# A change to a kernel

A Trainium2 kernel in raw Bass. Each change is traced through the code before it is run; then its result is given, and at the end why.

## The kernel

This version passes the check below. Parts that the changes do not touch are left out, as marked.

~~~python
from contextlib import ExitStack
import concourse.bass as bass
from concourse import mybir
F32 = mybir.dt.float32
F32R = mybir.dt.float32r
BF16 = mybir.dt.bfloat16
F16 = mybir.dt.float16
U32 = mybir.dt.uint32
I32 = mybir.dt.int32
ALU = mybir.AluOpType
ACT = mybir.ActivationFunctionType
AX = mybir.AxisListType
ds = bass.ds
P = 128
PLAIN_WORDS = 20480
SPLIT_WORDS = 29696
# ... lines 17 to 19 left out
def moe_attention_layer(nc, x, wq_t, wk_t, wv_t, wo_t, bq, bk, bv, bo, gate_t, beta,
                        gate_w, up_w, down_w, sh_gate, sh_up, sh_down, out):
    B, S, D = x.shape
    E = gate_w.shape[0]
    M = gate_w.shape[2]
    KD = D // P
    MC = M // P
    T = S // P
    NT = B * T
    H = 16
# ... lines 30 to 44 left out
    xn_d = nc.dram_tensor("xn_d", (B * S, D), F32).ap()
# ... lines 46 to 50 left out
    with ctx:
        def sb(name, shape, dt):
            return ctx.enter_context(nc.sbuf_tensor(name, shape, dt))
        def sem(name):
            return ctx.enter_context(nc.semaphore(name))
        psum = ctx.enter_context(nc.psum_tensor("psum", [P, 8, 512], F32))
# ... lines 57 to 71 left out
        split_take = layout(split_arena, SPLIT_WORDS)
        ident = sb("ident", [P, P], F32)
        before = sb("before", [P, P], BF16)
# ... lines 75 to 94 left out
        def hold(eng, semaphore, value):
            eng.wait_ge(semaphore, value)
            eng.sem_inc(s_passed, 1)
        def after(eng, semaphore, value):
            if not (isinstance(value, int) and value <= 0):
                eng.wait_ge(semaphore, value)
        def hold_after(eng, semaphore, value):
            if not (isinstance(value, int) and value <= 0):
                hold(eng, semaphore, value)
        def is_first(b):
            return isinstance(b, int) and b == 0
        def projected(eng):
            eng.drain().then_inc(s_proj, 1)
            eng.wait_ge(s_proj, 4)
        PASSES = ((0, 0), (0, 1), (1, 0))
        def split_products(pe, out, chunks, begins=True, ends=True):
            for c, (lhs_t, rhs) in enumerate(chunks):
                for k, (p, q) in enumerate(PASSES):
                    last = pe.matmul(out, lhs_t(p), rhs(q), start=(begins and c == 0 and k == 0),
                                     stop=(ends and c == len(chunks) - 1 and k == 2),
                                     skip_group_check=not (begins and ends))
            return last
# ... lines 117 to 144 left out
        both = plain_take(T, 2, E)
# ... lines 146 to 157 left out
        earlier = plain_take(E)
# ... lines 159 to 176 left out
        split_take = layout(split_arena, SPLIT_WORDS)
        split_take(2, KD, D)
        wqk = split_take(2, 2, KD, D)
        wvg = split_take(2, KD, L)
        p_xt = split_take(ROW_SLOTS, 2, KD, S)
        p_qk = split_take(2, 2, 2, KD, S)
        member = sb("member", [P, T, E], BF16)
        stats = sb("stats", [P, 2, 2 * T, 6], F32)
        part = sb("part", [P, 10, 2 * T], F32)
# ... lines 186 to 249 left out
        def over_turns(turn):
            for t in range(-2, B + 2):
                turn(t, t % ROW_SLOTS, t // ROW_SLOTS)
        def at(t, r, q, k):
            b = t + k
            if isinstance(b, int) and not 0 <= b < B:
# ... lines 256 to 259 left out
        def store_qk(sp, b, v, which=(0, 1)):
            for k in which:
                dram = (q_d, k_d)[k]
                sp.wait_ge(p_lo, 4 * b + 2 * k + 6)
                for part in range(2):
                    sp.dma_start(dram[ds(b, 1), :, part if k == 0 else 1 - part, :].rearrange(
                        "o (m p) s -> p (o m) s", p=P), p_qk[:, v, k, part, :, :].bitcast(F32)
                        ).then_inc(p_qst[v], 16)
        def p_sync(sp):
            def load(b, u):
                sp.dma_start(p_x[:, u, :, :], xf[ds(b * S, S), :].rearrange("(a p) d -> p a d", p=P)
# ... lines 271 to 286 left out
            def turn(t, r, q):
                b, u, n = at(t, r, q, 4)
                if b is not None and t >= 0:
                    sp.wait_ge(p_xnr, t + 1)
                    load(b, u)
                b, u, n = at(t, r, q, -2)
                if b is not None and b < B - 1:
                    store_qk(sp, b, u % 2)
                b, u, n = at(t, r, q, 0)
                if b is not None:
                    v = u % 2
                    sp.wait_ge(p_vb, T * b + T)
                    sp.dma_start(v_d[ds(b, 1), :, :, :].rearrange("o p a c -> p (o a c)"),
                                 p_v[:, v, :, :].rearrange("p a c -> p (a c)")).then_inc(p_vst[v], 16)
            over_turns(turn)
# ... lines 302 to 353 left out
        def p_tensor(pe):
            def turn_rows(b, v):
                pe.wait_ge(p_xnr, b + 1)
                after(pe, p_xlo, b)
                after(pe, p_rd, b - 2)
                after(pe, p_or, b - 2)
                for c in range(KD):
                    for a in range(T):
                        last = pe.transpose(psum[:, c, a * P:(a + 1) * P],
                                            p_xn[:, v, a, c * P:(c + 1) * P], ident[:, :])
                last.then_inc(p_tr, 1)
            def queries_or_keys(b, v, k, chunks=range(KD)):
                for m in chunks:
                    pe.wait_ge(p_lo, 4 * b + 2 * k + m + 1)
                    split_products(pe, psum[:, 2 + 2 * k + m, :], [
                        (lambda part, c=c: wqk[:, part, k, c, m * P:(m + 1) * P],
                         lambda part, c=c: p_xt[:, v, part, c, :]) for c in range(KD)]).then_inc(p_mm, 1)
            def values_and_logits(b, v):
                pe.wait_ge(p_xlo, b + 1)
                for a in range(T):
                    after(pe, p_vb, T * b + a - 1)
                    out = psum[:, 6 + a % 2, 0:L]
                    split_products(pe, out, [
                        (lambda part, c=c: p_xt[:, v, part, c, a * P:(a + 1) * P],
                         lambda part, c=c: wvg[:, part, c, :]) for c in range(KD)]).then_inc(p_vm, 1)
            def prefix(b):
                pe.wait_ge(p_mb, b + 1)
                pe.wait_ge(p_xlo, min(b + 3, B) if isinstance(b, int) else b + 3)
# ... lines 382 to 403 left out
            def list_runs():
                pe.wait_ge(p_rs, RUN_STEPS)
                for n, (first, second) in enumerate(((own_f, own_f), (unit_id[:, 0:1], unit_id[:, 1:2]))):
                    at = 128 + 64 * n
                    pe.matmul(psum[0:1, 0, at:at + NLIST], first[0:NBLK, :], in_list[0:NBLK, 0:NLIST],
# ... lines 409 to 412 left out
            def turn(t, r, q):
                old_b, old_u, _ = at(t, r, q, -2)
                done_b, _, _ = at(t, r, q, -1)
                b, u, _ = at(t, r, q, 0)
                next_b, next_u, _ = at(t, r, q, 1)
                if t == B + 1:
                    rank_blocks()
                if old_b is not None:
                    queries_or_keys(old_b, old_u, 0)
                if next_b is not None:
                    turn_rows(next_b, next_u % 2)
                elif done_b is not None and b is None:
                    prefix(done_b)
                if t == B + 1:
                    list_runs()
                    queries_or_keys(old_b, old_u, 1, (0,))
                    tokens_to_slots(old_b, old_u % 2)
                    queries_or_keys(old_b, old_u, 1, (1,))
                    return
                if old_b is not None:
                    queries_or_keys(old_b, old_u, 1)
                if b is not None:
                    if isinstance(b, int) and b == 0:
                        pe.wait_ge(s_wlo, 3)
                    values_and_logits(b, u)
                    if done_b is not None:
                        prefix(done_b)
                if old_b is not None:
                    tokens_to_slots(old_b, old_u % 2)
            pe.sem_inc(p_om, 2)
            pe.wait_ge(s_const, 6)
            over_turns(turn)
# ... lines 445 to 450 left out
        def p_scalar(act):
            def root(g):
                w = len(GROUPS[g]) * T
                act.wait_ge(p_ln, LN * g + 3)
                act.activation(part[:, 9, 0:w], part[:, 4, 0:w], ACT.Sqrt, bias=eps[:, 0:1]).then_inc(p_root, 1)
            def normalise(b, u, n):
# ... lines 457 to 459 left out
                after(act, p_xst[v], 16 * pairs(u, n))
                after(act, p_tr, b - 1)
# ... lines 462 to 467 left out
                act.dma_start(xn_d[ds(b * S, S), :].rearrange("(a p) d -> p a d", p=P),
                              p_xn[:, v, :, :]).then_inc(p_xst[v], 16)
            def rows_hi(b, u):
                act.wait_ge(p_tr, b + 1)
                for c in range(KD):
                    act.activation(p_xt[:, u, 0, c, :], psum[:, c, :], ACT.Identity,
                                   accum_out=xsum[:, c, ds(b, 1)]).then_inc(p_xhi, 1)
            def proj_hi(b, u, n, k):
                v = u % 2
                if k == 0:
                    after(act, p_qst[v], 64 * pairs(u, n))
# ... lines 479 to 482 left out
            def mark_column(b, u, n):
                done, a = (2 * T - MARKED) * b + n - MARKED, b % FOUR * T + n // 2
                act.wait_ge(p_ps, 6 * b + 4)
                after(act, p_ch, done if b == B - 1 and n == MARKED else done - 1)
# ... lines 487 to 489 left out
                after(act, p_om, b + 1)
                act.activation(in_col[:, u % 2, n, :], apart[:, n % 2, :], ACT.Relu, bias=within[:, a:a + 1],
                               scale=within_neg[:, a:a + 1]).then_inc(p_ch, 1)
            def values_out(b, u, n, tiles):
                v = u % 2
                if tiles[0] == 0:
                    after(act, p_vst[v], 16 * pairs(u, n))
                    after(act, p_at, b - 1)
                for a in tiles:
                    act.wait_ge(p_vm, T * b + a + 1)
                    act.copy(p_v[:, v, a, :], psum[:, 6 + a % 2, 0:L]).then_inc(p_vb, 1)
            def turn(t, r, q):
                now, later, next_, old = (at(t, r, q, k) for k in (0, 2, 1, -2))
                if t == B + 1:
                    for n in range(MARKED, 2 * T):
                        mark_column(old[0], old[1], n)
                if old[0] is not None:
                    if isinstance(t, int) and t == 2:
                        act.wait_ge(s_small, 64)
                    proj_hi(*old, 0)
                if begins_group(t) is not None:
                    root(begins_group(t))
                if next_[0] is not None:
                    rows_hi(next_[0], next_[1])
                if old[0] is not None:
                    proj_hi(*old, 1)
                for a in range(T):
                    if now[0] is not None:
                        values_out(*now, (a,))
                    if old[0] is not None and t < B + 1 and a > 0 and MARKED + a - 1 < 2 * T:
                        mark_column(old[0], old[1], MARKED + a - 1)
                if later[0] is not None:
                    normalise(*later)
                if isinstance(t, int) and t == -2:
                    act.wait_ge(s_wqk, 32)
                    for n in range(2):
                        act.copy(wqk[:, 0, n, :, :].rearrange("p k n -> p (k n)"), wqk_raw[:, n, :]).then_inc(s_whi, 1)
                    act.wait_ge(s_wvg, 32)
                    act.copy(wvg[:, 0, :, :], wvg_raw[:, :, :]).then_inc(s_whi, 1)
            act.wait_ge(s_const, 1)
            over_turns(turn)
        def p_vector(dve):
# ... lines 532 to 545 left out
            def variance(g):
# ... lines 547 to 550 left out
                dve.tensor_tensor(part[:, 0, 0:w], m0, m1, ALU.add)
                dve.tensor_tensor(part[:, 1, 0:w], m0, m1, ALU.subtract)
                then(dve.tensor_tensor(part[:, 2, 0:w], q0, q1, ALU.add))
                dve.tensor_scalar(mean[:, 0:w], part[:, 0, 0:w], 0.5, None, ALU.mult)
                then(dve.scalar_tensor_tensor(out=part[:, 3, 0:w], in0=part[:, 1, 0:w], scalar=0.25,
                                              in1=part[:, 1, 0:w], op0=ALU.mult, op1=ALU.mult))
                then(dve.scalar_tensor_tensor(out=part[:, 4, 0:w], in0=part[:, 2, 0:w], scalar=1.0 / D,
                                              in1=part[:, 3, 0:w], op0=ALU.mult, op1=ALU.add))
            def inverse_root(g):
# ... lines 560 to 562 left out
                raw = part[:, 5, 0:w]
                dve.wait_ge(p_root, g + 1)
                then(dve.reciprocal(raw, part[:, 9, 0:w]))
                then(dve.scalar_tensor_tensor(out=part[:, 6, 0:w], in0=part[:, 4, 0:w], scalar=EPS,
                                              in1=raw, op0=ALU.add, op1=ALU.mult))
                then(dve.tensor_tensor(part[:, 7, 0:w], part[:, 6, 0:w], raw, ALU.mult))
                then(dve.tensor_scalar(part[:, 8, 0:w], part[:, 7, 0:w], -0.5, 1.5, ALU.mult, ALU.add))
                if g >= 2:
                    dve.wait_ge(p_xnr, GROUPS[g - 2][-1] + 1)
                then(dve.tensor_tensor(rstd[:, s, 0:w], part[:, 8, 0:w], raw, ALU.mult))
# ... lines 573 to 575 left out
            def choose(b, u):
                logits = p_v[:, u % 2, :, D:L]
                then, k = chain(p_rt, RT, b)
                if isinstance(b, int) and b == 0:
# ... lines 580 to 597 left out
                then(dve.tensor_reduce(coef[:, ds(b * T, T), :], both[:, :, :, :], AX.X, ALU.add))
                assert k[0] == 14
            def allot(b):
# ... lines 601 to 604 left out
                upto = passed[:, ds(b + 1, 1), :].rearrange("p o e -> p (o e)")
# ... lines 606 to 627 left out
                dve.tensor_copy(slot[:, ds(b * T, T), :], slot_f[:, :, :]).then_inc(p_at, 1)
            def rows_lo(b, u):
                for c in range(KD):
                    dve.wait_ge(p_xhi, 2 * b + c + 1)
                    last = dve.tensor_tensor(p_xt[:, u, 1, c, :], psum[:, c, :],
                                             p_xt[:, u, 0, c, :].bitcast(F32), ALU.subtract)
                last.then_inc(p_xlo, 1)
# ... lines 635 to 641 left out
            def token_places(b):
# ... lines 643 to 650 left out
                if g > 0 and b % FOUR == FOUR - 1:
                    dve.wait_ge(p_or, b + 2)
                    dve.tensor_scalar(order_t[:, :], here, 1.0, float(FOUR * S * g), ALU.min, ALU.mult)
# ... lines 654 to 756 left out
            def turn(t, r, q):
                ahead, later, next_, done, old = (at(t, r, q, k) for k in (3, 2, 1, -1, -2))
                if t <= 0:
                    statistics(*later)
                if t >= 0 and ahead[0] is not None:
                    statistics(*ahead)
                if begins_group(t) is not None:
                    variance(begins_group(t))
                if done[0] is not None:
                    choose(done[0], done[1])
                if begins_group(t) is not None:
                    inverse_root(begins_group(t))
                if isinstance(t, int) and t == -2:
                    first_state()
                    split_weights()
                if next_[0] is not None:
                    rows_lo(next_[0], next_[1])
                if isinstance(t, int) and t == B:
                    allot(done[0])
                if t == B + 1:
                    run_places()
                    last_columns()
                    run_list()
                    proj_lo(old[0], old[1], 0)
                    token_places(old[0])
                    order_known()
                    proj_lo(old[0], old[1], 1)
                    return
                if old[0] is not None:
                    proj_lo(old[0], old[1], 0)
                    proj_lo(old[0], old[1], 1)
                if done[0] is not None and not (isinstance(t, int) and t == B):
                    allot(done[0])
                if t == B:
                    block_use()
                if old[0] is not None:
                    token_places(old[0])
            dve.sem_inc(p_lo, 2 * KD)
            dve.sem_inc(p_or, 1)
            over_turns(turn)
        split_take = layout(split_arena, SPLIT_WORDS)
        split_take(2, KD, D)
        c_w = split_take(2, 2, 3, 1024)
        c_xt = split_take(2, 2, KD, S)
        c_h = split_take(2, 2, MC, S)
        b_k = split_take(G, 2, S)
        plain_take = layout(plain_arena, PLAIN_WORDS)
        c_x = plain_take(T, D)
        c_sg = plain_take(2, S)
        c_y = plain_take(2, T, D)
        c_hf = plain_take(2, S)
# ... lines 808 to 818 left out
        b_wlo = sem("b_shared_lo")
# ... lines 820 to 840 left out
        def gate_up(pe, m, out, w, xt):
            for n in range(2):
                last = split_products(pe, out(m, n), [
                    (lambda part, c=c: w(part, n, c * M + m * P, P), lambda part, c=c: xt(part, c))
                    for c in range(KD)])
            return last
        def down(pe, m, tiles, h, w):
            for a in range(tiles):
                for k, (p, q) in enumerate(PASSES):
                    last = pe.matmul(psum[:, 6 + a // 2, (a % 2) * D:(a % 2 + 1) * D],
                                     h(p, m, a), w(q, 2, m * D, D),
                                     start=(m == 0 and k == 0 and a % 2 == 0), stop=(m == MC - 1 and k == 2),
                                     skip_group_check=True)
            return last
        def is_last(i):
            return isinstance(i, int) and i == ROUNDS
# ... lines 857 to 871 left out
        def over_runs(eng, body):
            with eng.Fori(0, ROUNDS - 1) as i:
# ... lines 874 to 876 left out
                body(ROUNDS - 1, k)
            body(ROUNDS, 0)
# ... lines 879 to 888 stand in the diff
        b_y = plain_take(2, T, D)
        b_sg = plain_take(S)
        b_gg = plain_take(S)
        b_hf = plain_take(2, S)
# ... lines 893 to 895 left out
        b_u = plain_take(2, S)
        b_uc = plain_take(2, S)
        b_zb = plain_take(2, S)
# ... lines 899 to 902 left out
        b_vt = sb("b_vt", [P, KD], F32)
        b_cf = sb("b_cf", [P, T, 2], F32)
# ... lines 905 to 910 stand in the diff
                at = 64 * par
                for k, (dram, tile) in enumerate(((q_d, b_q), (k_d, b_k))):
                    rows = dram[ds(b, 1), g * 64:(g + 1) * 64, :, :].rearrange(
# ... lines 914 to 917 left out
        def c_sync(sp):
            def weights(e, n):
                for k, w in enumerate((gate_w, up_w, down_w)):
# ... lines 921 to 926 left out
                    sp.dma_start(c_raw[:, k, :].rearrange("p (k n) -> p k n", n=rowsz),
                                 w[ds(e, 1), :, :].rearrange("o (k p) n -> p (o k) n", p=P)).then_inc(c_ldw[k], 16)
# ... lines 929 to 938 left out
            def zero_bare():
# ... lines 940 to 942 left out
                for n in range(NBARE):
                    unit = sp.value_load(sched[0:1, 1, NRUN + n:NRUN + n + 1], min_val=0, max_val=2 * NBLK - 1)
                    sp.dma_start(y_d[ds(HALF * unit, HALF), :].rearrange("(a p) d -> p a d", p=P),
                                 c_zeros[:, :].unsqueeze(1).to_broadcast([P, T // 2, D])).then_inc(c_bare, 16)
            def body(i, k):
                if is_last(i):
# ... lines 949 to 951 left out
                    sp.wait_ge(b_kz, 1)
# ... lines 953 to 958 stand in the diff
                weights(sp.value_load(sched[0:1, 0, ds(place, 1)], min_val=0, max_val=E - 1), n)
                if isinstance(i, int) and k == 2:
                    zero_bare()
                if isinstance(i, int) and k == 3:
                    load_shared()
            over_runs(sp, body)
        def c_gpsimd(pool):
            def gather(i, k):
                n, wide, place, _ = run(i, k)
                v, tiles = k % 2, (T if wide else T // 2)
                unit = pool.value_load(sched[0:1, 1, ds(place, 1)], min_val=0, max_val=2 * NBLK - (2 if wide else 1))
                pool.tensor_copy(run_ix[:, v, 0:tiles], order[:, ds(2 * unit, tiles)]).then_inc(c_ix, 1)
                hold(pool, c_ix, n + 1)
                for a in range(tiles):
                    pool.indirect_dma_start(c_x[:, a, :], None, xn_d,
# ... lines 974 to 996 left out
            def body(i, k):
# ... lines 998 to 1002 left out
                if not (isinstance(n, int) and n == NRUN - 2):
# ... lines 1004 to 1009 left out
        def c_tensor(pe):
            def turn(wide):
                tiles = T if wide else T // 2
                for c in range(KD):
                    for a in range(tiles):
                        last = pe.transpose(psum[:, 4 + c, a * P:(a + 1) * P],
                                            c_x[:, a, c * P:(c + 1) * P], ident[:, :])
                last.then_inc(c_tr, 1)
            pe.wait_ge(c_ldx, 16 * T)
            turn(True)
            def body(i, k):
# ... lines 1021 to 1023 left out
                w = lambda part, n, at, cols: c_w[:, u, part, n, at:at + cols]
                pe.wait_ge(c_xlo, n + 1)
                pe.wait_ge(c_wlo, 2 * n + 2)
                for m in range(MC):
# ... lines 1028 to 1031 left out
                    gate_up(pe, m, lambda m, n: product(m, n, wide), w,
                            lambda part, c: c_xt[:, u, part, c, 0:cols]).then_inc(c_gu, 1)
                if not is_last(i):
                    _, wide_next, _, gathered = run(i, k + 1)
                    pe.wait_ge(c_ldx, 16 * gathered + 16 * (T if wide_next else T // 2))
                    turn(wide_next)
                pe.wait_ge(c_yc, 2 * n + 2)
                pe.wait_ge(c_dlo, n + 1)
                for m in range(MC):
                    pe.wait_ge(c_hlo, 4 * n + m + 3)
                    last = down(pe, m, tiles, lambda part, m, a: c_h[:, u, part, m, a * P:(a + 1) * P], w)
                last.then_inc(c_dn, 1)
            over_runs(pe, body)
        def c_scalar(act):
            def w_hi(v, piece, n):
                act.wait_ge(c_ldw[piece], 16 * n + 16)
                act.copy(c_w[:, v, 0, piece, :], c_raw[:, piece, :]).then_inc(c_whi, 1)
            def x_hi(v, n, wide):
                cols = S if wide else S // 2
                act.wait_ge(c_tr, n + 1)
                for c in range(KD):
                    act.copy(c_xt[:, v, 0, c, 0:cols], psum[:, 4 + c, 0:cols]).then_inc(c_xhi, 1)
# ... lines 1054 to 1067 left out
            act.copy(wo[:, 0, :, :], wo_raw[:, :, :]).then_inc(s_whi, 1)
            def body(i, k):
# ... lines 1070 to 1073 left out
                def hid_hi(m):
                    act.wait_ge(c_mul, 4 * n + m + 3)
                    act.copy(c_h[:, u, 0, m, 0:cols], c_hf[:, m % 2, 0:cols]).then_inc(c_hhi, 1)
                for m in range(MC):
# ... lines 1078 to 1087 left out
                hid_hi(MC - 1)
# ... lines 1089 to 1092 left out
                if isinstance(i, int) and i == ROUNDS - 1 and k == 2:
                    act.wait_ge(c_bare, 16 * NBARE)
                unit = act.value_load(sched[0:1, 1, ds(place, 1)], min_val=0, max_val=2 * NBLK - (2 if wide else 1))
                act.wait_ge(c_yc, 2 * n + 4)
                act.dma_start(y_d[ds(HALF * unit, tiles * P), :].rearrange("(a p) d -> p a d", p=P),
# ... lines 1098 to 1101 left out
        def c_vector(dve):
# ... lines 1103 to 1106 left out
            def x_lo(v, n, wide):
                cols = S if wide else S // 2
# ... lines 1109 to 1113 left out
            def shared_lo(j):
                dve.wait_ge(b_whi, j + 1)
                dve.scalar_tensor_tensor(out=b_w[:, 1, j, :], in0=b_raw[:, j, :], scalar=(0.5 if j == 2 else 1.0),
                                         in1=b_w[:, 0, j, :].bitcast(F32),
                                         op0=ALU.mult, op1=ALU.subtract).then_inc(b_wlo, 1)
# ... lines 1119 to 1125 left out
            dve.tensor_scalar(bv_col[:, :], bv_col[:, :], 1.0 + S * ATTN_EPS, None, ALU.mult).then_inc(p_bvs, 1)
# ... lines 1127 to 1131 left out
            def body(i, k):
# ... lines 1133 to 1140 left out
                for m in range(MC):
# ... lines 1142 to 1151 left out
                hid_lo(MC - 1)
# ... lines 1153 to 1156 left out
                for h in range(tiles // 2):
                    dve.tensor_copy(c_y[:, u, 2 * h:2 * h + 2, :].rearrange("p a d -> p (a d)"),
# ... lines 1159 to 1170 stand in the diff
        b_up = sem("b_up")
        b_silu = sem("b_silu")
        b_gt = sem("b_gate_factor")
        b_mul = sem("b_hidden")
        b_hhi = sem("b_hidden_hi")
# ... lines 1176 to 1180 left out
        b_nlo = sem("b_maxima_lo")
# ... lines 1182 to 1185 left out
        b_ue = sem("b_sums_copied")
# ... lines 1187 to 1200 left out
        b_f = sem("b_routed_added")
        b_fin = sem("b_result_half_ready")
        b_st = sem("b_result_stored")
# ... lines 1204 to 1215 stand in the diff
            b = t + (h - lag) // H
            return (b, (h - lag) % H) if valid(b) else (None, None)
        def due_group(t, h, lag):
            b, r = due(t, h, lag)
            return (b, r // 4) if r is not None and r % 4 == 0 else (None, None)
        def due_chunk(t, h, lag):
# ... lines 1222 to 1235 stand in the diff
                hold_after(sp, b_vc, 4 * b + g - 1)
                sp.dma_start(b_vd[:, s, :, :], v_d[ds(b, 1), :, :, g * 64:(g + 1) * 64].rearrange(
# ... lines 1238 to 1240 left out
                sp.dma_start(rz_d[c, :, :].rearrange("h (k s) -> (h k) s", s=64), b_rz[0:64, c, :]).then_inc(b_rs, 16)
            def spread_reciprocal(b, c):
# ... lines 1243 to 1249 stand in the diff
                        store_reciprocal(b, c)
                    b, c = due_chunk(t, h, LAG_SP)
                    if b is not None:
                        spread_reciprocal(b, c)
                    if h in (3, 7) and valid(t):
                        load_qk(sp, t, (h + 5) // 4)
                    if h in (11, 15) and valid(t + 1):
                        load_qk(sp, t + 1, h // 15)
# ... lines 1258 to 1267 stand in the diff
                                     ).then_inc(b_ldo, 16)
            turns(sp, turn)
        def b_gpsimd(pool):
# ... lines 1271 to 1282 left out
                pool.tensor_tensor(b_uc[:, c, :], b_uc[:, c, :], b_zb[:, c, :], ALU.mult).then_inc(b_uz, 1)
            def context_lo(b, c):
# ... lines 1285 to 1293 stand in the diff
                if k == 0:
                    pool.wait_ge(b_f, 6 * b) if not is_first(b) else None
# ... lines 1296 to 1303 left out
            def add_routed(b, half, n):
                v = b_o[:, 2 * half:2 * half + 2, :]
# ... lines 1306 to 1312 stand in the diff
                        zero_masked(b, r // 4, r % 4 // 2)
                    b, c = due_chunk(t, h, LAG_N)
                    if b is not None:
                        normalise(b, c)
# ... lines 1317 to 1325 stand in the diff
                        gather(t - 1, h - 4)
                    if h in (12, 14) and valid(t - 1):
                        add_bias(t - 1, (h - 12) // 2)
            pool.wait_ge(c_dlo, NRUN)
            pool.wait_ge(b_wlo, 3)
# ... lines 1331 to 1333 left out
            turns(pool, turn)
        def b_tensor(pe):
            def scores(b, r):
# ... lines 1337 to 1339 left out
                for par in range(2):
                    rows = slice(64 * par, 64 * par + 48)
                    after(pe, b_mx, 32 * b + 2 * r + par - 1)
# ... lines 1343 to 1348 left out
                    last.then_inc(b_s, 1)
            def turn_maxima(b, g):
# ... lines 1351 to 1357 stand in the diff
                if r % 4 == 0:
                    pe.wait_ge(b_ldm[g % 2], 16 * (2 * b + g // 2) + 16)
                    pe.wait_ge(b_ldl[g % 2], 16 * (2 * b + g // 2) + 16)
                after(pe, b_ex, 32 * b + 2 * r)
# ... lines 1362 to 1371 left out
            def values(b, g):
                s = g % 2
                if is_first(b) and g == 0:
                    pe.wait_ge(b_zeroed, 2)
                pe.wait_ge(b_vc, 4 * b + g + 1)
# ... lines 1377 to 1383 stand in the diff
                        last = pe.matmul(psum[32 * r:32 * r + 32, 4, j * P:(j + n) * P],
                                         b_v[:, s, j, DH * r:DH * (r + 1), :].rearrange("p d w -> p (d w)"),
                                         b_pt[:, s, r, 2 * j:2 * j + n, :],
                                         start=(j == 0), stop=(j == T - 1), skip_group_check=True)
                last.then_inc(b_pv, 1)
# ... lines 1389 to 1397 stand in the diff
                last.then_inc(b_tr, 1)
            def gate_or_up(b, m, n):
# ... lines 1400 to 1410 stand in the diff
                    (lambda part, c=c: b_w[:, part, n, c * M + m * P:c * M + (m + 1) * P],
                     lambda part, c=c: b_xt[:, part, c, :]) for c in range(KD)]).then_inc(b_gu if n == 0 else b_up, 1)
# ... lines 1413 to 1427 stand in the diff
                out = psum[:, 7 - a // 2, (a % 2) * D:(a % 2 + 1) * D]
                if a == 0:
                    pe.wait_ge(b_clo, 2 * b + c + 1)
                last = split_products(pe, out, [(lambda part: b_cx[:, part, c, a * P:(a + 1) * P],
                                                 lambda part: wo[:, part, c, :])],
# ... lines 1433 to 1445 stand in the diff
                        scores(b, r)
                    b, r = due(t, h, LAG_T)
                    if b is not None:
                        scores_t(b, r)
                    b, g = due_group(t, h, LAG_V)
                    if b is not None:
                        values(b, g)
# ... lines 1453 to 1464 stand in the diff
                act.wait_ge(b_nt, 4 * b + g + 1)
                after(act, b_ldm[g % 2], 16 * (2 * b + g // 2))
                act.copy(b_m[0:16, g % 2, 0, :], psum[0:16, 5, 0:P]).then_inc(b_nhi, 1)
# ... lines 1468 to 1472 left out
            def maxima_lo_out(b, g):
                act.wait_ge(b_nlo, 4 * b + g + 1)
                load_maxima(b, g, 1).then_inc(b_ldl[g % 2], 16)
            def exponentials(b, r):
                g, p, half = r // 4, r % 4 // 2, r % 2
                if is_first(b) and r == 0:
                    act.wait_ge(b_wlo, 3)
                if r % 4 == 0:
                    after(act, b_pv, 4 * b + g - 1)
# ... lines 1482 to 1486 left out
            def interleave_values(b, g):
                s = g % 2
                act.wait_ge(b_ldv[s], 16 * (2 * b + g // 2) + 16)
                after(act, b_pv, 4 * b + g - 1)
                act.copy(b_v[:, s, :, :, 0].rearrange("p a c -> p (a c)"), b_vd[:, s, :, :].rearrange("p a c -> p (a c)")
                         ).then_inc(b_vc, 1)
            def copy_sums(b, g):
                act.wait_ge(b_pv, 4 * b + g + 1)
                after(act, b_zl[g % 2], 16 * (2 * b + g // 2))
                after(act, b_ul[g % 2], 16 * (2 * b + g // 2))
                act.copy(b_u[:, g % 2, :], psum[:, 4, :]).then_inc(b_ue, 1)
                c, at = g // 2, 32 * (g % 2)
                act.wait_ge(b_ue, 4 * b + g + 1)
                if g % 2 == 0:
                    after(act, b_clo, 2 * b + c - 1)
                act.dma_start(b_zc[at:at + 32, c, :], b_u[1:P:32, g % 2, :]).then_inc(b_zl[g % 2], 16)
                act.dma_start(b_uc[2 * at:2 * at + 64, c, :], b_u[0:P:2, g % 2, :]).then_inc(b_ul[g % 2], 16)
            def context_hi(b, c):
# ... lines 1505 to 1508 left out
                act.copy(b_cx[:, 0, c, :], b_uc[:, c, :]).then_inc(b_chi, 1)
            def silu(b, m):
# ... lines 1511 to 1519 stand in the diff
            def stage(b):
                if is_first(b):
                    for u in range(2):
                        act.wait_ge(c_st[u], 16 * ((NRUN + 1 - u) // 2) + 16)
                after(act, b_ga[1], 64 * b)
                if is_first(b):
                    act.wait_ge(s_coef, 1)
                act.copy(b_ix[:, :, :], slot[:, ds(b * T, T), :])
                act.copy(b_cf[:, :, :], coef[:, ds(b * T, T), :]).then_inc(b_stg, 1)
            def stage_total(b):
                after(act, b_clo, 2 * b)
                act.copy(b_vt[:, :], vtot[:, ds(b, 1), :].rearrange("p o g -> p (o g)")).then_inc(b_vts, 1)
            def scale_routed(b, k):
                half, a, n = k // 4, k // 2, k % 2
                if k == 0:
# ... lines 1535 to 1541 stand in the diff
                        maxima_hi(b, g)
                    b, r = due(t, h, LAG_T)
                    if b is not None:
                        exponentials(b, r)
                    b, g = due_group(t, h, 12)
                    if b is not None:
                        interleave_values(b, g)
                    b, m = step_due(t, h, 9)
                    if b is not None:
                        silu(b, m)
# ... lines 1552 to 1566 stand in the diff
                    for k in {12: (0, 1, 2), 14: (3, 4)}.get(h, ()):
                        if valid(t - 1):
                            scale_routed(t - 1, k)
                    for k in {0: (5, 6), 1: (7,)}.get(h, ()):
                        if valid(t - 2):
                            scale_routed(t - 2, k)
                    if h == 9 and valid(t - 2):
                        act.wait_ge(b_fin, 2 * (t - 2) + 2)
                        act.dma_start(of[ds((t - 2) * S, S), :].rearrange("(a p) d -> p a d", p=P),
                                      b_o[:, :, :]).then_inc(b_st, 16)
                    b, g = due_group(t, h, LAG_M)
                    if b is not None:
                        maxima_lo_out(b, g)
            turns(act, turn)
            act.wait_ge(b_st, 16 * B)
        def b_vector(dve):
# ... lines 1583 to 1594 left out
            def maxima_lo(b, g):
                dve.wait_ge(b_nhi, 4 * b + g + 1)
                after(dve, b_ldl[g % 2], 16 * (2 * b + g // 2))
                dve.tensor_tensor(b_m[0:16, g % 2, 1, :], psum[0:16, 5, 0:P],
                                  b_m[0:16, g % 2, 0, :].bitcast(F32), ALU.subtract).then_inc(b_nlo, 1)
            def gate_factor(b, m):
                dve.wait_ge(b_silu, 4 * b + m + 1)
                after(dve, b_mul, 4 * b + m)
                dve.scalar_tensor_tensor(out=b_gg[:, :], in0=b_sg[:, :], scalar=1.0, in1=psum[:, 7, :],
                                         op0=ALU.add, op1=ALU.mult).then_inc(b_gt, 1)
            def hidden(b, m):
                dve.wait_ge(b_up, 4 * b + m + 1)
                dve.wait_ge(b_gt, 4 * b + m + 1)
                after(dve, b_hlo, 4 * b + m - 1)
                dve.tensor_tensor(b_hf[:, m % 2, :], psum[:, 6, :], b_gg[:, :], ALU.mult).then_inc(b_mul, 1)
            def reciprocals(b, c):
                for s in range(2):
                    dve.wait_ge(b_zl[s], 16 * (2 * b + c) + 16)
                after(dve, b_rs, 16 * (2 * b + c - 1))
                dve.reciprocal(b_rz[0:64, c, :], b_zc[0:64, c, :]).then_inc(b_rc, 1)
            def rows_lo(b, c):
                dve.wait_ge(b_xhi, 2 * b + c + 1)
                dve.tensor_tensor(b_xt[:, 1, c, :], psum[:, 5 - c, :],
                                  b_xt[:, 0, c, :].bitcast(F32), ALU.subtract).then_inc(b_xlo, 1)
            def finish(b, half):
                dve.wait_ge(b_yy, 4 * b + 2 * half + 2)
# ... lines 1621 to 1627 stand in the diff
                        masked_max(b, r)
                    b, g = due_group(t, h, LAG_M)
                    if b is not None:
                        maxima_lo(b, g)
                    b, m = step_due(t, h, 10)
                    if b is not None:
                        hidden(b, m)
                    b, m = step_due(t, h, 9)
                    if b is not None:
                        gate_factor(b, m)
# ... lines 1638 to 1645 stand in the diff
            turns(dve, turn)
        @block.sync
# ... lines 1648 to 1700 left out
~~~

## The check

Each version is built for the chip and then run in the instruction-level simulator with its race detector on. The run must end, and the outputs must be finite and agree with the reference within bounds. A version can fail by a data race, a semaphore race, a deadlock, NaN or inf, wrong values, a read of memory that it has not written, or a refusal by the build. The simulator fills memory that was never written with NaN and refuses most reads of bytes that still belong to an earlier tile.

## Change 1, to the kernel above

~~~diff
--- before.py
+++ after.py
@@ -879,10 +879,12 @@
         split_take = layout(split_arena, SPLIT_WORDS)
         split_take(2, KD, D)
         b_xt = split_take(2, KD, S)
-        b_h = split_take(2, MC, S)
+        b_h_even = split_take(2, MC, S)
         split_take(2 * 3 * 1024)
         b_cx = split_take(2, KD, S)
         b_m = split_take(2, 2, P)
+        b_h_odd = split_take(2, MC, S)
+        b_h = (b_h_even, b_h_odd)
         plain_take = layout(plain_arena, PLAIN_WORDS)
         b_x = plain_take(T, D)
         b_o = plain_take(T, D)
@@ -905,6 +907,8 @@
         b_ix = sb("b_ix", [P, T, 2], U32)
         b_ldqk = [sem(f"b_qk_loaded{g}") for g in range(G)]
         b_t = sem("b_scores_transposed")
+        b_tr = sem("b_rows_transposed")
+        b_ldx = sem("b_rows_loaded")
         def load_qk(sp, b, g):
             hold_after(sp, b_t, 32 * b + 8 * g + 8 - 32)
             for par in range(2):
@@ -953,6 +957,7 @@
                     sp.wait_ge(c_dn, NRUN)
                     load_qk(sp, 0, 0)
                     load_qk(sp, 0, 1)
+                    load_rows(sp, 0)
                     return
                 n, _, _, _ = run(i, k)
                 _, _, place, _ = run(i, k + 1)
@@ -1159,12 +1164,10 @@
                                     psum[:, 6 + h, :]).then_inc(c_yc, 1 if wide else 2)
             over_runs(dve, body)
         b_zeroed = sem("b_zeroed")
-        b_ldx = sem("b_rows_loaded")
         b_ldo = sem("b_x_loaded")
         b_ldm = [sem(f"b_maxima_hi_loaded{s}") for s in range(2)]
         b_ldl = [sem(f"b_maxima_lo_loaded{s}") for s in range(2)]
         b_ldv = [sem(f"b_v_loaded{s}") for s in range(2)]
-        b_tr = sem("b_rows_transposed")
         b_xhi = sem("b_xt_hi")
         b_xlo = sem("b_xt_lo")
         b_gu = sem("b_gate")
@@ -1204,12 +1207,13 @@
         LAG_TM, LAG_M, LAG_T, LAG_SEL, LAG_V, LAG_U = 5, 6, 8, 10, 14, 15
         LAG_RC, LAG_RS, LAG_SP, LAG_N, LAG_CH, LAG_CL = 17, 18, 19, 21, 22, 23
         def turns(eng, turn):
-            turn(0)
-            turn(1)
-            with eng.Fori(2, B - 1) as t:
-                turn(t)
-            for t in range(B - 1, B + 2):
-                turn(t)
+            turn(0, 0)
+            turn(1, 1)
+            with eng.Fori(2, B - 2, 2) as t:
+                turn(t, 0)
+                turn(t + 1, 1)
+            for t in range(B - 2, B + 2):
+                turn(t, t % 2)
         def valid(b):
             return not isinstance(b, int) or 0 <= b < B
         def due(t, h, lag):
@@ -1222,14 +1226,18 @@
             b, g = due_group(t, h, lag)
             return (b, g // 2) if g is not None and g % 2 == 1 else (None, None)
         def step_due(t, h, first):
-            b, m = t - 1 + (h - first) // H, (h - first) % H
+            b, m = t + (h - first) // H, (h - first) % H
             return (b, m // 2) if m < 2 * MC and m % 2 == 0 and valid(b) else (None, None)
-        def chunk_due(t, h):
-            if h == 1 and valid(t - 2):
-                return t - 2, 3
-            if h in (11, 13, 15) and valid(t - 1):
-                return t - 1, (h - 11) // 2
-            return None, None
+        def chunk_due(t, h, odd):
+            if h == 1 and valid(t - 1):
+                return t - 1, 3, 1 - odd
+            if h in (11, 13, 15) and valid(t):
+                return t, (h - 11) // 2, odd
+            return None, None, None
+        def load_rows(sp, b):
+            hold_after(sp, b_tr, 2 * b)
+            sp.dma_start(b_x[:, :, :], xn_d[ds(b * S, S), :].rearrange("(a p) d -> p a d", p=P)
+                         ).then_inc(b_ldx, 16)
         def b_sync(sp):
             def load_v(b, g):
                 s = g % 2
@@ -1243,7 +1251,7 @@
                 hold(sp, b_rs, 16 * (2 * b + c) + 16)
                 sp.dma_start(b_zb[:, c, :], rz_d[c, :, :].unsqueeze(1).to_broadcast([2 * HG, DH, S])
                              ).then_inc(b_zbl[c], 16)
-            def turn(t):
+            def turn(t, odd):
                 for h in range(H):
                     b, c = due_chunk(t, h, LAG_RS)
                     if b is not None:
@@ -1258,10 +1266,8 @@
                     b, g = due_group(t, h, 7)
                     if b is not None:
                         load_v(b, g)
-                    if h == 8 and valid(t):
-                        hold_after(sp, b_tr, 2 * t)
-                        sp.dma_start(b_x[:, :, :], xn_d[ds(t * S, S), :].rearrange("(a p) d -> p a d", p=P)
-                                     ).then_inc(b_ldx, 16)
+                    if h == 8 and valid(t + 1):
+                        load_rows(sp, t + 1)
                     if h == 10 and valid(t - 1):
                         hold_after(sp, b_st, 16 * (t - 1))
                         sp.dma_start(b_o[:, :, :], xf[ds((t - 1) * S, S), :].rearrange("(a p) d -> p a d", p=P)
@@ -1285,9 +1291,9 @@
                 pool.wait_ge(b_chi, 2 * b + c + 1)
                 pool.tensor_tensor(b_cx[:, 1, c, :], b_uc[:, c, :], b_cx[:, 0, c, :].bitcast(F32),
                                    ALU.subtract).then_inc(b_clo, 1)
-            def hidden_lo(b, m):
+            def hidden_lo(b, m, odd):
                 pool.wait_ge(b_hhi, 4 * b + m + 1)
-                pool.tensor_tensor(b_h[:, 1, m, :], b_hf[:, m % 2, :], b_h[:, 0, m, :].bitcast(F32),
+                pool.tensor_tensor(b_h[odd][:, 1, m, :], b_hf[:, m % 2, :], b_h[odd][:, 0, m, :].bitcast(F32),
                                    ALU.subtract).then_inc(b_hlo, 1)
             def gather(b, k):
                 half, a, n = k // 4, k // 2, k % 2
@@ -1306,7 +1312,7 @@
                 pool.wait_ge(b_sc, 8 * b + 4 * half + 4)
                 pool.wait_ge(b_f, 6 * b + (half + 1 if n == 0 else 2 * half + 3))
                 pool.tensor_tensor(v, v, b_y[:, n, 2 * half:2 * half + 2, :], ALU.add).then_inc(b_f, 1)
-            def turn(t):
+            def turn(t, odd):
                 for h in range(H):
                     b, r = due(t, h, LAG_SEL)
                     if b is not None and r % 2 == 0:
@@ -1317,9 +1323,9 @@
                     b, c = due_chunk(t, h, LAG_CL)
                     if b is not None:
                         context_lo(b, c)
-                    b, m = chunk_due(t, h)
-                    if b is not None:
-                        hidden_lo(b, m)
+                    b, m, v = chunk_due(t, h, odd)
+                    if b is not None:
+                        hidden_lo(b, m, v)
                     if h < 4 and valid(t - 2):
                         add_routed(t - 2, h // 2, h % 2)
                     if 4 <= h < 12 and valid(t - 1):
@@ -1351,7 +1357,7 @@
                 pe.wait_ge(b_mx, 32 * b + 8 * g + 8)
                 after(pe, b_nlo, 4 * b + g)
                 if g == 0:
-                    after(pe, b_xlo, 2 * b - 1)
+                    pe.wait_ge(b_xlo, 2 * b + 1)
                 pe.transpose(psum[:, 5, 0:P], b_nm[:, g % 2, :], ident[:, :]).then_inc(b_nt, 1)
             def scores_t(b, r):
                 g, p, half = r // 4, r % 4 // 2, r % 2
@@ -1377,7 +1383,7 @@
                 pe.wait_ge(b_sel, 8 * b + 2 * g + 2)
                 after(pe, b_ue, 4 * b + g)
                 if g == 2:
-                    pe.wait_ge(b_xlo, 2 * b + 2)
+                    pe.wait_ge(b_xlo, 2 * B if isinstance(b, int) and b == B - 1 else 2 * b + 4)
                 for j in range(T):
                     n = 1 if j == T - 1 else 2
                     for r in range(HG):
@@ -1389,9 +1395,9 @@
             def turn_rows(b, c):
                 if c == 0:
                     pe.wait_ge(b_ldx, 16 * b + 16)
-                    pe.wait_ge(b_nlo, 4 * b + 4)
+                    after(pe, b_nlo, 4 * b)
                 else:
-                    pe.wait_ge(b_ue, 4 * b + 2)
+                    after(pe, b_ue, 4 * b - 2)
                 for a in range(T):
                     last = pe.transpose(psum[:, 5 - c, a * P:(a + 1) * P],
                                         b_x[:, a, c * P:(c + 1) * P], ident[:, :])
@@ -1400,11 +1406,13 @@
                 if n == 0:
                     if m == 0:
                         pe.wait_ge(b_xlo, 2 * b + 2)
-                        after(pe, b_fin, 2 * (b - 1) + 1)
+                        if is_first(b):
+                            pe.wait_ge(b_wlo, 3)
+                        after(pe, b_fin, 2 * (b - 2) + 1)
                     else:
                         pe.wait_ge(b_gt, 4 * b + m)
                 elif m == 0:
-                    after(pe, b_fin, 2 * (b - 1) + 2)
+                    after(pe, b_fin, 2 * (b - 2) + 2)
                 else:
                     pe.wait_ge(b_mul, 4 * b + m)
                 split_products(pe, psum[:, 7 - n, :], [
@@ -1413,15 +1421,16 @@
             HIDDEN = [(0, 0), (0, 1), (1, 0), (1, 1), (0, 2), (0, 3), (1, 2), (1, 3)] + [
                 (m, a) for m in range(2, MC) for a in range(T)]
             CONTEXT = [(c, a) for half in range(2) for c in range(KD) for a in (2 * half, 2 * half + 1)]
-            def project_hidden(b, m, a):
+            def project_hidden(b, m, a, odd):
+                gated = 4 * B if isinstance(b, int) and b == B - 1 else 4 * b + 8
                 out = psum[:, 7 - a // 2, (a % 2) * D:(a % 2 + 1) * D]
                 if a == 0:
                     pe.wait_ge(b_hlo, 4 * b + m + 1)
                     if m == 0:
-                        pe.wait_ge(b_gt, 4 * b + 4)
+                        pe.wait_ge(b_gt, gated)
                 if a == 2 and m == 0:
-                    pe.wait_ge(b_mul, 4 * b + 4)
-                split_products(pe, out, [(lambda part: b_h[:, part, m, a * P:(a + 1) * P],
+                    pe.wait_ge(b_mul, gated)
+                split_products(pe, out, [(lambda part: b_h[odd][:, part, m, a * P:(a + 1) * P],
                                           lambda part: b_w[:, part, 2, m * D:(m + 1) * D])],
                                begins=(m == 0 and a % 2 == 0), ends=False)
             def project_context(b, c, a):
@@ -1433,13 +1442,13 @@
                                       begins=False, ends=(c == KD - 1))
                 if c == KD - 1:
                     last.then_inc(b_yy, 1)
-            def project(b, h):
+            def project(b, h, odd):
                 for n in range(3 * h, 3 * h + 3):
                     if n < len(HIDDEN):
-                        project_hidden(b, *HIDDEN[n])
+                        project_hidden(b, *HIDDEN[n], odd)
                     else:
                         project_context(b, *CONTEXT[n - len(HIDDEN)])
-            def turn(t):
+            def turn(t, odd):
                 for h in range(H):
                     b, r = due(t, h, 0)
                     if b is not None:
@@ -1453,12 +1462,12 @@
                     b, g = due_group(t, h, LAG_TM)
                     if b is not None:
                         turn_maxima(b, g)
-                    if h in (3, 4) and valid(t - 1):
-                        turn_rows(t - 1, h - 3)
-                    if h >= 8 and valid(t - 1):
-                        gate_or_up(t - 1, (h - 8) // 2, h % 2)
+                    if h in (3, 4) and valid(t):
+                        turn_rows(t, h - 3)
+                    if h >= 8 and valid(t):
+                        gate_or_up(t, (h - 8) // 2, h % 2)
                     if h < 8 and valid(t - 2):
-                        project(t - 2, h)
+                        project(t - 2, h, odd)
             turns(pe, turn)
         def b_scalar(act):
             def maxima_hi(b, g):
@@ -1511,9 +1520,9 @@
                 act.wait_ge(b_gu, 4 * b + m + 1)
                 after(act, b_gt, 4 * b + m)
                 act.activation(b_sg[:, :], psum[:, 7, :], ACT.Tanh, scale=0.5).then_inc(b_silu, 1)
-            def hidden_hi(b, m):
+            def hidden_hi(b, m, odd):
                 act.wait_ge(b_mul, 4 * b + m + 1)
-                act.copy(b_h[:, 0, m, :], b_hf[:, m % 2, :]).then_inc(b_hhi, 1)
+                act.copy(b_h[odd][:, 0, m, :], b_hf[:, m % 2, :]).then_inc(b_hhi, 1)
             def rows_hi(b, c):
                 act.wait_ge(b_tr, 2 * b + c + 1)
                 act.copy(b_xt[:, 0, c, :], psum[:, 5 - c, :]).then_inc(b_xhi, 1)
@@ -1535,7 +1544,7 @@
                     act.wait_ge(b_stg, b + 1)
                 act.wait_ge(b_ga[half], 64 * b + 64)
                 act.activation(b_y[:, n, a, :], b_y[:, n, a, :], ACT.Copy, scale=b_cf[:, a, n:n + 1]).then_inc(b_sc, 1)
-            def turn(t):
+            def turn(t, odd):
                 for h in range(H):
                     b, g = due_group(t, h, LAG_M)
                     if b is not None:
@@ -1552,15 +1561,15 @@
                     b, g = due_group(t, h, LAG_U)
                     if b is not None:
                         copy_sums(b, g)
-                    b, m = chunk_due(t, h)
-                    if b is not None:
-                        hidden_hi(b, m)
+                    b, m, v = chunk_due(t, h, odd)
+                    if b is not None:
+                        hidden_hi(b, m, v)
                     if h == 2 and valid(t - 1):
                         stage(t - 1)
                     if h == 5 and valid(t - 1):
                         stage_total(t - 1)
-                    if h in (4, 5) and valid(t - 1):
-                        rows_hi(t - 1, h - 4)
+                    if h in (4, 5) and valid(t):
+                        rows_hi(t, h - 4)
                     b, c = due_chunk(t, h, LAG_CH)
                     if b is not None:
                         context_hi(b, c)
@@ -1621,7 +1630,7 @@
                 dve.wait_ge(b_f, 6 * b + 2 * half + 4)
                 v = b_o[:, 2 * half:2 * half + 2, :].rearrange("p a d -> p (a d)")
                 dve.tensor_tensor(v, psum[:, 7 - half, :], v, ALU.add).then_inc(b_fin, 1)
-            def turn(t):
+            def turn(t, odd):
                 for h in range(H):
                     b, r = due(t, h, 0)
                     if b is not None:
@@ -1638,8 +1647,8 @@
                     b, c = due_chunk(t, h, LAG_RC)
                     if b is not None:
                         reciprocals(b, c)
-                    if h in (4, 5) and valid(t - 1):
-                        rows_lo(t - 1, h - 4)
+                    if h in (4, 5) and valid(t):
+                        rows_lo(t, h - 4)
                     if h in (7, 8) and valid(t - 2):
                         finish(t - 2, h - 7)
             dve.wait_ge(b_nz, 1)
~~~

### Trace

1. Hunks in order.
- Split arena: `b_h` becomes `b_h_even` plus `b_h_odd`, added after `b_m`.
- `b_tr` and `b_ldx` are declared earlier.
- `c_sync`'s last body gains `load_rows(sp, 0)`.
- `turns` passes a parity and unrolls the Fori by two.
- `step_due` and `chunk_due` move one block earlier.
- Row loads, `turn_rows`, `rows_hi`, `rows_lo` and `gate_or_up` move from block t-1 to t. `project` stays at t-2.
- Waits change in `turn_maxima` (PSUM bank 5), `values` (bank 4), `turn_rows`, `gate_or_up` and `project_hidden` (banks 7 and 6).

2. Space. D=256, KD=2, S=512, T=4 and MC=4 follow from the shapes (two D halves fill a 512-word bank, and steps count 4 per block). The take is 1024 + `b_xt` 2048 + 4096 + 6144 + `b_cx` 2048 + `b_m` 512 = 15872, then `b_h_odd` ends at 19968 of 29696. The c layout ends with `b_k` at 25600..29696, which is clear of it. `b_h_odd` lies over `c_xt` slot 1 and the start of `c_h`. Its first write is in turn 1, after PE has left phase c. Whether later left-out lines take from the split arena is not shown.

3. First row load. Does `load_rows(sp, 0)` overwrite `c_x`, which sits at plain words 0..1024 as `b_x` does? It follows `sp.wait_ge(c_dn, NRUN)`. PE waited for each gather on `c_ldx` and transposed `c_x` before the last `c_dn` that this wait counts, and the Trainium skill (TensorE) states matmuls complete in program order. The hold value 2*0 is skipped. The function is defined before the engine bodies are called, and the semaphores it names are declared above. The number of holds on `s_passed` is unchanged: blocks 1 to B-1.

4. Later loads. Turn t, h=8 loads t+1 after `b_tr` >= 2t+2, which is both transposes of block t, issued by PE at h=3 and 4 of that turn. Turn 0 loads row 1, and turn B-2 loads B-1. `b_ldx` for block b is 16b+16, with one load per block and none overlapping. Closed.

5. Bank 5. At turn t, h=3, `turn_rows(t,0)` waits `b_nlo` >= 4t. Group 3 of t-1 is turned at h=1 (lag 5) and its `maxima_lo` runs at h=2, so the count is reachable and covers the last reader. `turn_maxima(t,0)` at h=5 waits `b_xlo` >= 2t+1, which `rows_lo(t,0)` gives at h=4. At t=0 the first wait is skipped. The preceding phase c readers of bank 5 were covered by PE's `c_xlo` wait.

6. Bank 4. At h=4, `turn_rows(t,1)` waits `b_ue` >= 4t-2 = 4(t-1)+2, i.e. groups 0 and 1 of block t-1 copied (h=3 is group 1). Group 2 of t-1 at h=6 waits `b_xlo` >= 2(t-1)+4 = 2t+2, both halves of block t. For block B-1 the value is 2B, since no block B exists. Could `values(0,0)` at turn 0, h=14 overwrite unread rows? `gate_or_up(0,0,0)` at h=8 already waited `b_xlo` >= 2.

7. Banks 6 and 7, middle trip t=4. `project(2,·)` at h=0..7 first needs `b_gt` >= 4*2+8 = 16, which is block 3 complete. The first a=2 entry, at h=1, needs `b_mul` >= 16. `hidden(3,3)` runs at turn 4, h=0 on dve. Then `finish(2)` at h=7,8 gives `b_fin` 5 and 6, and `gate_or_up(4,0,·)` at h=8,9 waits 2*2+1=5 and 6. For the last block, 4*B is exact.

8. First trips. `gate_or_up(0,0,0)` writes bank 7 while phase c's dve copies read banks 6 and 7. Its `b_xlo` >= 2 comes from `rows_lo`, behind those copies on dve. The act queue also waits `c_yc` for its store before `rows_hi`, and `rows_lo` waits `b_xhi`, so a semaphore chain also exists.
For block 1 the `b_fin` values are -1 and 0, so both waits are skipped, and no project runs in turn 1. Does anything hold bank 6 until `hidden(0,3)` has read it? Act's `hidden_hi(0,3)` at turn 1, h=1 waits `b_mul` >= 4. Then `rows_hi(1,·)` at h=4,5 raises `b_xhi`, `rows_lo` waits for that, and PE waits `b_xlo` >= 4. `hidden(0,3)` waited `b_gt` >= 4, so bank 7 is covered by the same chain.

9. `b_h` parity. In turn t, `chunk_due` gives block t-1 chunk 3 with `1 - odd` at h=1, and block t chunks 0 to 2 with `odd` at h=11, 13 and 15. `project(t-2)` uses `odd`, the parity of t-2. Turn 3 rewrites `b_h_odd` at h=11 only after `b_mul(3,0)`, which needs PE's up product at h=9, behind project(1) on that queue. The `t % 2` tail matches for an even B. An odd B would make the pair loop disagree; B is not printed, but `FOUR` blocks per group point to a multiple of 4.

10. Single buffers. `b_xt` is rewritten for t after `b_tr`, behind `gate_or_up(t-1)` on PE. `b_hf[m%2]` waits `b_hlo` >= 4b+m-1, which covers m-2. `b_sg` and `b_gg` (plain 4096..5120) lie over `c_hf`. `b_gu` follows PE's `c_hlo` waits, so those reads have ended. The shared weights are now read at turn 0. The added `pe.wait_ge(b_wlo, 3)` covers them, and `shared_lo` belongs to `c_vector`.

11. Deadlock. Is there a ring at turn t? PE h=8 needs `finish(t-2,0)`. Dve h=7 needs `b_yy` from PE h=6 and `b_f` from pool h<4. Pool h=1 needs `hidden_hi(t-1,3)` from act h=1, which needs `hidden(t-1,3)` at dve h=0, fed by PE in turn t-1. Each edge points to an earlier step, except pool h=1 to act h=1, which goes on to dve h=0. At h=9 silu, gate factor and up follow the old order. In turn B, h=0 still yields block B-1 chunk 3, and turn B+1 projects B-1 on complete counts.

12. Forecast: every new wait value matches a producer issued earlier. The riskiest new access is block 1's gate and up writing banks 7 and 6 with no `b_fin` wait, closed by `b_xlo` >= 4 through `b_xhi` and `hidden_hi`. The residual doubt is the unseen allocations and the parity of B. A pass is expected.

Verdict before the run: it passes the check (chance of passing: 83 in 100).

### Result

The version failed with a data race.

~~~text
PsumBankConflict: PSUM bank conflict (core 0): PE WRITE(psum) and the earlier DVE READ(psum) both use PSUM bank 7, partitions 0-31, and nothing orders them: the earlier instruction is DVE instruction #3784 and engine PE is only synchronized with DVE instructions through #3782.
Prior Instruction I-9594 : DVE TensorTensor wait:S[b_routed_added]>=88 out=[dt.float32@plain_arena_set+1024:[[20480, 128], [1, 512]]] in=[dt.float32@psum_set+3584:[[4096, 128], [1, 512]], dt.float32@plain_arena_set+1024:[[20480, 128], [1, 512]]] op=AluOpType.add  update:S[b_result_half_ready]++1
Current Instruction I-15312 :  PE Matmult wait:S[b_gate_factor]>=64 out=[dt.float32@psum_set+3584:[[4096, 128], [1, 256]]] in=[dt.float32r@split_arena_set+9216:[[29696, 128], [1, 256]], dt.float32r@split_arena_set+15872:[[29696, 128], [1, 128]]] start_tensor_calc=True stop_tensor_calc=False tile_size=(128, 128) tile_position=(0, 0) 
~~~

## Trying a fix

The read waits `b_routed_added` >= 88 = 6*14+4, so it is `finish(14, 0)`. The write waits `b_gate_factor` >= 64 and reads split word 15872, where `b_h_odd` begins: `project_hidden(15, 0, 0)`, with B = 16. Earlier blocks get their order from `gate_or_up(b + 1)`, which waits `b_fin` up to 2*(b - 1) + 2 before `project(b)`. That changed line, formerly for b - 1, leaves block 15 uncovered: no `gate_or_up(16)` exists. The last `b_fin` waits reach only 28, block 13, and `gated` orders hidden readers alone. Bank 6 has the same gap against `finish(14, 1)`. The last projection needs `b_fin` >= 29 before bank 7 and >= 30 before bank 6. Waits limited to block B-1 avoid a negative count in the loop, where b starts at 0.

~~~diff
--- before.py
+++ after.py
@@ -1429,6 +1429,10 @@
                     if m == 0:
                         pe.wait_ge(b_gt, gated)
+                        if isinstance(b, int) and b == B - 1:
+                            pe.wait_ge(b_fin, 2 * b - 1)
                 if a == 2 and m == 0:
                     pe.wait_ge(b_mul, gated)
+                    if isinstance(b, int) and b == B - 1:
+                        pe.wait_ge(b_fin, 2 * b)
                 split_products(pe, out, [(lambda part: b_h[odd][:, part, m, a * P:(a + 1) * P],
                                           lambda part: b_w[:, part, 2, m * D:(m + 1) * D])],
~~~

For block 15 the waits are 29 and 30, exactly the two increments of `finish(14, ·)`, each placed before the first matmul into its bank. They cannot close a ring: `finish(14, ·)` stands at turn 16, h=7 and 8, and needs PE only through turn 16, h=7, while the waits stand in turn 17. No space or loop count changes. A fault later in turn 17 could still have been hidden, but the conflict came near the end of the run. Chance of passing: 91 in 100.

The patched version passed the check.

The pass confirms the missing order against `finish(14, ·)` for both banks together; no run tested the bank 6 wait alone, and the patched version was not run on a chip. The patch cures the fault: each wait counts exactly the read that its first matmul could overtake. It gives up no part of the change, since only the last block waits more and that order is required. The printed code shows no other place to mend.

## Why change 1 failed

The rule is the message's and the Trainium skill's (PSUM): a PE write and a VectorE access to one bank and quadrant must be ordered.

Before the change these lines were protected by the block's own gates: `gate_or_up(b)` waited `2 * (b - 1) + 1` and `2 * (b - 1) + 2` on `b_fin`, so `project(b)`, later on the same queue, followed `finish(b-1)` for the last block too.

A chip could go wrong in two ways: a collision, or `start` overwriting block 14's sum before it is read. Whether the timing overlaps there is not run.

The trace in hindsight. Step 7 went wrong. It ran the middle trip correctly, then closed the tail with "For the last block, 4*B is exact". That shows that the count is reachable, not that it implies the same order: for every other block the value names the next block's gates, for the last block its own.

The printed lines showed it. In turn B, `valid(t)` is false, so PE issues no `gate_or_up` and waits on `b_fin` nowhere. Turn B+1 then issues `project(B-1)`, whose other wait before its first write, `b_hlo`, concerns only the hidden rows.

Step 11's "projects B-1 on complete counts" and step 12's "every new wait value matches a producer" hold, but they too speak of counts that arrive and not of the order against `finish(B-2, ·)`. Step 12's forecast of a pass was false, and it named block 1's start as the riskiest access, while the fault was at the other end of the loop.

Step 1 also misstated one move: the row loads go from block t to block t+1, as step 4 has it, and not from t-1 to t. The failure does not turn on this.

To carry over. When a pipelining change lets a wait on the next block's work stand in for freeing a shared PSUM bank, run the last block, which has no successor, and check which reader its substituted wait value really covers.
